# A change to a kernel

A Trainium2 kernel in raw Bass for eight cores. Each change is traced through the code before it is run; then its result is given, and at the end why.

## The inputs

The reference program's inputs, by name, type and shape, before any split over the cores:

~~~text
x: float32 [64, 256, 256]
ctx_1024: float32 [64, 120, 256]
mask_BxSxS2_bf1: bool [64, 256, 120]
g_xattn: float32 [1]
g_ffn: float32 [1]
L0_xattn_Wk: float32 [256, 256]
L0_xattn_bk: float32 [256]
L0_xattn_Wq: float32 [256, 256]
L0_xattn_bq: float32 [256]
L0_xattn_Wv: float32 [256, 256]
L0_xattn_bv: float32 [256]
L0_xattn_Wo: float32 [256, 256]
L0_xattn_bo: float32 [256]
L0_ffn_w_router: float32 [256, 16]
L0_ffn_w_fc: float32 [16, 256, 128]
L0_ffn_w_gate: float32 [16, 256, 128]
L0_ffn_w_proj: float32 [16, 128, 256]
~~~

## The kernel

This version passes the check below. Parts that the changes do not touch are left out, as marked.

~~~python
from contextlib import ExitStack
import numpy as np
import concourse.bass as bass
from concourse import mybir
F32 = mybir.dt.float32
F32R = mybir.dt.float32r
BF16 = mybir.dt.bfloat16
U8 = mybir.dt.uint8
U32 = mybir.dt.uint32
ACT = mybir.ActivationFunctionType
ALU = mybir.AluOpType
AX = mybir.AxisListType.X
# ... lines 13 to 15 left out
P = 128
HD = C // H
TT = T // P
CC = C // P
E, K, HE = 16, 2, 128
CAP = K * T // E
# ... lines 22 to 27 left out
MH = 8
BIG = float(2 ** 30)
EPS = 1e-5
SLOTS = E * CAP
QCH = SLOTS // P
EPC = P // CAP
# ... lines 34 to 39 left out
        self.sem, self.names = sem, names
    def upto(self, name, n=0):
        return n * len(self.names) + self.names.index(name) + 1
def build(nc, x, ctx_in, mask, g_x, g_f, Wk, bk, Wq, bq, Wv, bv, Wo, bo, w_r, w_fc, w_gate, w_proj,
          c_ident, c_upper, c_causal, c_iota, c_first, c_shift, out):
    st = ExitStack()
    with st:
        def sb(name, shape, dt=F32):
            return st.enter_context(nc.sbuf_tensor(name, shape, dt))
        def sem(name):
            return st.enter_context(nc.semaphore(name))
        def steps(name, names):
            return Steps(sem(name), names.split())
        wo = sb("wo", [P, CC, C])
        wq, wkv = sb("wq", [P, 2, CC, C], F32R), sb("wkv", [P, 2, CC, 2 * C], F32R)
        wr = sb("wr", [P, CC, 2 * E])
        wg, wf = sb("wg", [P, E, CC, HE]), sb("wf", [P, E, CC, HE])
        wp = sb("wp", [P, E, C])
        bqb, bkb, bvb, bob = (sb(n, [P, C]) for n in ("bqb", "bkb", "bvb", "bob"))
        tg_x, tg_f = sb("tg_x", [P, 1]), sb("tg_f", [P, 1])
# ... lines 60 to 64 left out
        iota = sb("iota", [P, CAP])
        first = sb("first", [P, E])
# ... lines 67 to 82 left out
        qscale = sb("qscale", [P, 2, TT])
# ... lines 84 to 106 left out
        prob, eq, p2, ohs, posd = (small(n) for n in "prob eq p2 ohs posd".split())
        glog = sb("glog", [P, GROUPS, TT, GB, E])
        pk, posc = small("pk"), small("posc")
        base = sb("base", [P, E])
        at, isum = sb("at", [P, TT, K, GB, E]), sb("isum", [P, TT, K, GB])
        idx = sb("idx", [P, GROUPS, TT, K, GB], U32)
        wk = sb("wk", [P, GROUPS, TT, K, GB])
        gm, gs, gr, wm1, m2, wm2 = (sb(n, [P, TT, GB]) for n in "gm gs gr wm1 m2 wm2".split())
        oh = sb("oh", [P, TT, K, GB, E], BF16)
        rk = sb("rk", [P, TT, K, GB, E])
        xh, xl = sb("xh", [P, GB, TT, C], F32R), sb("xl", [P, GB, TT, C], F32R)
        th = sb("th", [P, 2, 2, P])
        hid = sb("hid", [P, E, P])
        first_xnT = x1[:, LAST].rearrange("p t c -> p (t c)").rearrange("p (c t) -> p c t", c=CC)
        xe = work[:, :].rearrange("p (c e n) -> p c e n", c=CC, e=E)
        flat_rows = lambda a, n: a[:, :, :].rearrange("p a b -> p (a b)") if n == 2 else a[:, :, :, :].rearrange("p a b c -> p (a b c)")
        chunks = lambda a: a.rearrange("p (q c) -> p q c", q=QCH)
        by_expert = lambda a: a.rearrange("p (t e s) -> p t e s", t=TT, e=E)
        qcat_rows = qcat[:, :, :, :, :].rearrange("p t h r d -> p t (h r d)")
        disp = [by_expert(qcat_rows[:, j]) for j in range(2)]
        comb = [by_expert(xn2[:, 2 * m:2 * m + 2].rearrange("p b t c -> p (b t c)")) for m in range(COLLECTED)]
        kbd_rows = flat_rows(kbd, 2)
        combT = ([qT[:, 0:QCH], qT[:, QCH:2 * QCH]],
                 [chunks(kbd_rows[:, half * SLOTS * TT:(half + 1) * SLOTS * TT]) for half in range(2)])
        oe = ([chunks(flat_rows(xnT, 3)), chunks(flat_rows(kcat_all, 3))],
              [chunks(shiftq[:, :, :, :, :].rearrange("p a t f q -> p (a t f q)")), chunks(flat_rows(wq, 3))])
        staged_rows = sb("staged", [P, QCH, C])
        staged = (staged_rows[:, :, :], chunks(flat_rows(yu, 2)))
        x2T_rows = (staged_rows[:, :, :].rearrange("p q c -> p (q c)"), hid[:, E // 2:E, :].rearrange("p e n -> p (e n)"))
        x2T = [half[:, s * CC * T:(s + 1) * CC * T].rearrange("p (c t) -> p c t", c=CC) for half in x2T_rows for s in range(2)]
        in_dram = [nc.dram_tensor(f"outputs{n}", [SLOTS, C], F32, kind="Internal").ap() for n in range(GATHERED)]
        rows_of_entry = (xin, rows_qy, xb)
        ps = {f: [st.enter_context(nc.psum_tensor(f"ps_{f}{j}", [P, 512], F32)) for j in range(2)]
              for f in ("in", "max", "score", "out")}
        score_banks = ps["score"] + ps["max"]
        rank_bank = (ps["in"][1], ps["score"][0])
# ... lines 143 to 149 stand in the diff
        dve_c = steps("dve_c", "idents tbo")
        act_c = steps("act_c", "kv_hi q_hi gates shift")
        gps_c = steps("gps_c", "ones scales zeros kv_lo q_lo")
        pe_first = steps("pe_first", "k v")
        gps_r = steps("gps_r", "cast allow maskneg")
        gps_a = steps("gps_a", "veps rstd")
        gps_x = steps("gps_x", "xb")
        gps_d = steps("gps_d", "veps rstd")
        dve_r = steps("dve_r", "any row")
        dve_n = steps("dve_n", "stats aggr")
        dve_a = steps("dve_a", "xn xl kf klo qf qhi1 qlo0 qlo1")
        dve_k = steps("dve_k", "kTb")
        dve_v = steps("dve_v", "v")
        gps_l = steps("gps_l", "cl")
        act_l = steps("act_l", "cT")
        act_a = steps("act_a", "xnT khi qhi0 kTa qT0a qT0b qT1a qT1b")
        pe_a = steps("pe_a", "xnT kv q kTa kTb qT0a qT0b qT1a qT1b")
        pe_b = steps("pe_b", " ".join(f"max{u}" for u in range(8)) + " shT0 shT1")
        dve_b = steps("dve_b", " ".join(f"max{u}" for u in range(8)))
        act_b = steps("act_b", "shT0 shT1")
        pe_s = steps("pe_s", " ".join(f"s{u}" for u in range(8)))
        act_s = steps("act_s", " ".join(f"e{u}" for u in range(8)))
        pe_d = steps("pe_d", "pv0 pv1 yn0 yn1 yT wo x2T")
        act_d = steps("act_d", "yu0 yu1 yT x2T")
        pe_l, act_g, dve_gl = steps("pe_l", "lg turned"), steps("act_g", "lgT"), steps("dve_gl", "glog")
        dve_d = steps("dve_d", "rd0 rd1 y0 y1 x1 stats aggr xn2")
        act_h = steps("act_h", "xh")
        gps_h = steps("gps_h", "xl")
        of_pairs = lambda *ns: " ".join(" ".join(f"{n}{u}" for n in ns) for u in range(E // 2))
        of_entries = lambda *ns: " ".join(" ".join(f"{n[0]}{b}{n[1:]}" for n in ns) for b in range(GB))
        dve_t = steps("dve_t", "gm sub sc1 wm1 oh1 p2 m2 eq2 sc2 wm2 oh2 gs rk posd gr at slot sum idx w1 w2")
        dve_w = steps("dve_w", "ohs prob pk posc")
        act_t = steps("act_t", "gex")
        pe_t = steps("pe_t", "rk")
        dve_p = steps("dve_p", " ".join(f"disp{b}{t}" for b in range(GB) for t in range(TT)))
        dve_m = steps("dve_m", "xe31 " + of_pairs("ga", "hid"))
        act_m = steps("act_m", "xe00 xe01 xe10 xe11 xe20 xe21 xe30 " + of_pairs("th"))
        pe_m = steps("pe_m", " ".join(f"ds{b}0 ds{b}1" for b in range(GB)) + " " + of_pairs("gf"))
        pe_o = steps("pe_o", "pj0 pj1")
        act_o = steps("act_o", "oe0 oe1")
        dve_g = steps("dve_g", "first fin")
        dve_x = steps("dve_x", "take")
        gps_m = steps("gps_m", "comb")
        pe_w = steps("pe_w", "cT0 cT1")
        act_w = steps("act_w", "cT0 cT1")
        dve_l = steps("dve_l", "wl0 wl1")
        dve_o = steps("dve_o", "ol0 ol1")
        pe_c = steps("pe_c", "cl")
        dve_f = steps("dve_f", "fin")
        by_row = lambda w: w.rearrange("(c p) n -> p c n", p=P)
        staged_shift, staged_upper = work[:, 0:MH * S2], work[:, 1024:1024 + P]
        staged_k, staged_v, staged_q = (work[:, (4 + m) * CC * C:(5 + m) * CC * C].rearrange("p (c n) -> p c n", c=CC)
                                        for m in range(3))
        IDENT = [(ident[:, :], c_ident)]
        FIRST = [(staged_k, by_row(Wk)), (staged_v, by_row(Wv)), (staged_q, by_row(Wq))]
        BIASES = [(bkb[:, :], bk.partition_broadcast(P)), (bvb[:, :], bv.partition_broadcast(P)),
# ... lines 206 to 213 stand in the diff
                   (wp[:, :, :], w_proj.rearrange("e p c -> p e c"))]
        block = st.enter_context(nc.Block())
        @block.sync
        def _(sp):
            def load(n):
                sp.dma_start(xin[:, n], x[n].rearrange("(t p) c -> p t c", p=P)).then_inc(x_in[n], 16)
                sp.dma_start(msk[:, n], mask[n].rearrange("(t p) k -> p t k", p=P)).then_inc(m_in[n], 16)
                sp.dma_start(cin[:, n], ctx_in[n]).then_inc(c_in[n], 16)
            def store(n):
                sp.wait_ge(dve_g.sem, dve_g.upto("fin", n))
                sp.dma_start(out[n].rearrange("(t p) c -> p t c", p=P), x1[:, n]).then_inc(out_done, 16)
            def table(entries, landed):
                for dst, src in entries:
                    sp.dma_start(dst, src).then_inc(landed, 16)
            sp.dma_start(xin[:, 0], x[0].rearrange("(t p) c -> p t c", p=P)).then_inc(x_in[0], 16)
            table(IDENT, ident_in)
            sp.dma_start(cin[:, 0], ctx_in[0]).then_inc(c_in[0], 16)
            for weight, landed in zip(FIRST, (wk_in, wv_in, wq_in)):
                table([weight], landed)
            table(BIASES, biases_in)
# ... lines 234 to 239 stand in the diff
            for landed in (x_in, m_in, c_in):
                sp.wait_ge(landed[0], 16 * 2)
            table(EXPERTS[1:], experts_in)
            for n in range(GATHERED):
                sp.wait_ge(act_o.sem, act_o.upto("oe1", n))
                sp.dma_start(in_dram[n].rearrange("(q p) c -> p q c", p=P), staged[n % 2]).then_inc(staged_out[n % 2], 16)
                if n == GB - 1:
                    for b in range(2):
                        store(b)
            for n in range(2, GATHERED):
                store(n)
            sp.wait_ge(out_done, 16 * B)
        @block.gpsimd
        def _(gp):
            def allowed(b):
                s = b % 2
                gp.wait_ge(m_in[s], 16 * (b // 2 + 1))
                if b >= 1:
                    gp.wait_ge(dve_r.sem, dve_r.upto("any", b - 1))
                    gp.wait_ge(gps_r.sem, gps_r.upto("maskneg", b - 1))
                nc.gpsimd.tensor_tensor(held_gp[:, :], epst[:, :], power[:, :], ALU.mult)
                nc.gpsimd.tensor_copy(allow[:, :, :], msk[:, s]).then_inc(gps_r.sem, 1)
                gp.wait_ge(gps_r.sem, gps_r.upto("cast", b))
                nc.gpsimd.tensor_tensor(allow[:, :, :], allow[:, :, :], causal[:, :, :], ALU.mult).then_inc(gps_r.sem, 1)
            def mask_rows(b):
                s = b % 2
                gp.wait_ge(dve_r.sem, dve_r.upto("any", b))
                if b >= 2:
                    gp.wait_ge(pe_b.sem, pe_b.upto("shT1", b - 2))
                has = anyk[:, s].unsqueeze(2).broadcast_to([P, TT, S2])
# ... lines 270 to 273 left out
            def scale_in(b):
                gp.wait_ge(dve_n.sem, dve_n.upto("aggr", b))
                nc.gpsimd.tensor_tensor(veps[:, :], mv[:, :, 1], epst[:, :], ALU.add).then_inc(gps_a.sem, 1)
                gp.wait_ge(gps_a.sem, gps_a.upto("veps", b))
                nc.gpsimd.tensor_tensor(rstd[:, :], veps[:, :], power[:, :], ALU.pow).then_inc(gps_a.sem, 1)
# ... lines 279 to 281 left out
            def with_bias(b):
# ... lines 283 to 286 left out
                nc.gpsimd.tensor_tensor(xb[:, s], xin[:, s], bob[:, :].unsqueeze(1).broadcast_to([P, TT, C]),
                                        ALU.add).then_inc(gps_x.sem, 1)
            def scale_out(b):
                gp.wait_ge(dve_d.sem, dve_d.upto("aggr", b))
                nc.gpsimd.tensor_tensor(veps2[:, :], mv2[:, :, 1], epst[:, :], ALU.add).then_inc(gps_d.sem, 1)
# ... lines 292 to 296 left out
            def weigh(m):
                gp.wait_ge(dve_x.sem, dve_x.upto("take", m))
                for t in range(TT):
                    ins = nc.gpsimd.tensor_tensor(comb[m][:, t], comb[m][:, t], pk[:, t, GB - COLLECTED + m, :].unsqueeze(2)
                                                  .broadcast_to([P, E, CAP]), ALU.mult)
                ins.then_inc(gps_m.sem, 1)
            def gather(n):
                g, b, rows = n // GB, n % GB, rows_of_entry[n % 3]
                gp.wait_ge(dve_t.sem, dve_t.upto("idx", g))
                gp.wait_ge(staged_out[n % 2], 16 * (n // 2 + 1))
                if n >= 3:
                    gp.wait_ge(dve_g.sem, dve_g.upto("fin", n - 3))
                for t in range(TT):
                    for k in range(K):
                        nc.gpsimd.indirect_dma_start(rows[:, k, t, :], None, in_dram[n][:, :], bass.IndirectOffsetOnAxis(
                            ap=idx[:, g, t, k, b:b + 1], axis=0)).then_inc(rows_in[n % 3], 16)
            def step(b):
                prev, nxt, nxt2 = b >= 1, b + 1 < B, b + 2 < B
                if nxt2:
                    allowed(b + 2)
                if prev:
                    scale_out(b - 1)
                if nxt:
                    with_bias(b + 1)
                if nxt2:
                    scale_in(b + 2)
                if 2 <= b < GB + 2:
                    low_half(b - 2)
                if nxt2:
                    mask_rows(b + 2)
                    low_context(b + 2)
            nc.gpsimd.memset(ones[:, :], 1.0).then_inc(gps_c.sem, 1)
            nc.gpsimd.memset(power[:, :], -0.5)
            nc.gpsimd.memset(epst[:, :], EPS).then_inc(gps_c.sem, 1)
# ... lines 331 to 340 stand in the diff
            scale_in(1)
            allowed(1)
            low_context(1)
            gp.wait_ge(act_c.sem, act_c.upto("kv_hi"))
            nc.gpsimd.tensor_tensor(wkv[:, 1, :, 0:C], staged_k, wkv[:, 0, :, 0:C], ALU.subtract)
            nc.gpsimd.tensor_tensor(wkv[:, 1, :, C:2 * C], staged_v, wkv[:, 0, :, C:2 * C], ALU.subtract).then_inc(gps_c.sem, 1)
            gp.wait_ge(act_c.sem, act_c.upto("q_hi"))
            nc.gpsimd.tensor_tensor(wq[:, 1], staged_q, wq[:, 0], ALU.subtract).then_inc(gps_c.sem, 1)
            mask_rows(1)
            gp.wait_ge(dve_c.sem, dve_c.upto("tbo"))
            with_bias(0)
            for b in range(B + 1):
                step(b)
            for b in range(GB, B):
                low_half(b)
            for n in range(GB - 1):
                gather(n)
            for m in range(COLLECTED):
                weigh(m)
            for n in range(GB - 1, GATHERED):
                gather(n)
        @block.scalar
        def _(act):
            def load(n):
                s, b = n % 2, n - 2
                act.wait_ge(gps_x.sem, gps_x.upto("xb", b))
                act.dma_start(xin[:, s], x[n].rearrange("(t p) c -> p t c", p=P)).then_inc(x_in[s], 16)
                act.wait_ge(gps_r.sem, gps_r.upto("cast", b))
                act.dma_start(msk[:, s], mask[n].rearrange("(t p) k -> p t k", p=P)).then_inc(m_in[s], 16)
                if b == 0:
                    act.wait_ge(pe_first.sem, pe_first.upto("v"))
                else:
                    act.wait_ge(gps_l.sem, gps_l.upto("cl", b - 1))
                act.dma_start(cin[:, s], ctx_in[n]).then_inc(c_in[s], 16)
            def store(m):
                act.wait_ge(dve_f.sem, dve_f.upto("fin", m))
                n = GATHERED + m
                act.dma_start(out[n].rearrange("(t p) c -> p t c", p=P), x1[:, n]).then_inc(out_done, 16)
            def split_context(b):
                act.wait_ge(c_in[b % 2], 16 * (b // 2 + 1))
                if b >= 2:
                    act.wait_ge(pe_a.sem, pe_a.upto("kv", b - 1))
                nc.scalar.copy(cT[:, 0], cin[:, b % 2]).then_inc(act_l.sem, 1)
            def inputs_turned(b):
                act.wait_ge(pe_a.sem, pe_a.upto("xnT", b))
                nc.scalar.copy(xnT[:, 0] if b else first_xnT,
                               ps["in"][0][:, :].rearrange("p (c t) -> p c t", c=CC)).then_inc(act_a.sem, 1)
            def split_k(b):
                act.wait_ge(dve_a.sem, dve_a.upto("kf", b))
                nc.scalar.copy(kcat[:, :, 0:2, :], kf[:, :].rearrange("p (h d) -> p h d", h=H).unsqueeze(2)
                               .broadcast_to([S2, H, 2, HD])).then_inc(act_a.sem, 1)
            def split_q(b):
                act.wait_ge(dve_a.sem, dve_a.upto("qf", b))
                nc.scalar.activation(qcat[:, 0, :, 0:4:2, :], qf[:, 0, :].rearrange("p (h d) -> p h d", h=H)
                                     .unsqueeze(2).broadcast_to([P, H, 2, HD]), ACT.Copy,
                                     scale=qscale[:, b % 2, 0:1]).then_inc(act_a.sem, 1)
            def shifts(b):
                for f in range(H // MH):
                    act.wait_ge(pe_b.sem, pe_b.upto(f"shT{f}", b))
                    nc.scalar.copy(shiftT[:, f, :], ps["max"][f][:, 0:T]).then_inc(act_b.sem, 1)
            def exps(b, units):
                for u in units:
                    act.wait_ge(pe_s.sem, pe_s.upto(f"s{u}", b))
                    nc.scalar.activation(pT[0:S2, 2 * u:2 * u + 2, :], score_banks[u % 4][0:S2, :]
                                         .rearrange("p (h t) -> p h t", h=2), ACT.Exp).then_inc(act_s.sem, 1)
            def turn_k(b):
                act.wait_ge(pe_a.sem, pe_a.upto("kTa", b))
                blk = ps["score"][0][:, 0:4 * S2].rearrange("p (g k) -> p g k", g=4)
                nc.scalar.copy(kbd[0:QK, 0:8:2, 0:S2], blk[0:QK])
                nc.scalar.copy(kbd[QK:P, 1:8:2, 0:S2], blk[QK:P]).then_inc(act_a.sem, 1)
            def turn_q(b, t):
                for f in range(2):
                    act.wait_ge(pe_a.sem, pe_a.upto(f"qT{t}{'ab'[f]}", b))
                    nc.scalar.copy(qT[:, 4 * f:4 * f + 4, t * P:(t + 1) * P],
                                   ps["in"][f][:, :].rearrange("p (g t) -> p g t", g=4)).then_inc(act_a.sem, 1)
            def values(b, f):
                act.wait_ge(pe_d.sem, pe_d.upto(f"pv{f}", b))
                nc.scalar.copy(yu[:, 2 * f:2 * f + 2, :],
                               ps["out"][f][:, :].rearrange("p (g t) -> p g t", g=2)).then_inc(act_d.sem, 1)
            def heads_turned(b):
                act.wait_ge(pe_d.sem, pe_d.upto("yT", b))
                nc.scalar.copy(yT[:, :, :], ps["out"][0][:, :].rearrange("p (c t) -> p c t", c=CC)).then_inc(act_d.sem, 1)
            def norm_turned(b):
                act.wait_ge(pe_d.sem, pe_d.upto("x2T", b))
                nc.scalar.copy(x2T[b % GB], ps["out"][0][:, :].rearrange("p (c t) -> p c t", c=CC)).then_inc(act_d.sem, 1)
            def logits_out(g):
                act.wait_ge(pe_l.sem, pe_l.upto("lg", g))
# ... lines 428 to 436 left out
            def slots_filled(g, b):
                for c in range(CC if b < GB - 1 else 1):
                    act.wait_ge(pe_m.sem, pe_m.upto(f"ds{b}{c}", g))
                    nc.scalar.copy(xe[:, c, :, b * CAP:(b + 1) * CAP], slot_banks[b % 2][c][:, :]
# ... lines 441 to 471 left out
            def step(b):
# ... lines 473 to 475 left out
                if b == 0:
                    act.wait_ge(shift_in, 16 * len(SHIFT))
# ... lines 478 to 491 left out
                if nxt:
                    split_q(b + 1)
# ... lines 494 to 498 left out
                if prev and cur:
                    norm_turned(b - 1)
                if cur:
                    exps(b, range(4, 8))
                if b == GB:
                    logits_out(0)
                if nxt:
                    turn_k(b + 1)
                if cur:
                    values(b, 0)
                if nxt:
                    turn_q(b + 1, 0)
                if cur:
                    values(b, 1)
                if nxt:
                    turn_q(b + 1, 1)
                if b + 2 < B:
                    split_context(b + 2)
                if b == GB + 1:
                    exponentials(0)
            act.wait_ge(gps_c.sem, gps_c.upto("scales"))
            nc.scalar.activation(held_act[:, :], power[:, 0:1], ACT.Copy)
            inputs_turned(0)
            split_k(0)
            act.wait_ge(wk_in, 16)
            nc.scalar.copy(wkv[:, 0, :, 0:C], staged_k)
            act.wait_ge(wv_in, 16)
            nc.scalar.copy(wkv[:, 0, :, C:2 * C], staged_v).then_inc(act_c.sem, 1)
            act.wait_ge(wq_in, 16)
            nc.scalar.copy(wq[:, 0], staged_q).then_inc(act_c.sem, 1)
            split_context(1)
# ... lines 530 to 540 stand in the diff
            for n in range(GB - 1):
                outputs(n)
            for b in range(GB):
                slots_filled(1, b)
            outputs(GB - 1)
            gates(1)
            for n in range(GB, B):
                outputs(n)
                if n == GATHERED:
                    weights_turned(1)
            for m in range(COLLECTED):
                store(m)
        @block.vector
        def _(dve):
            V = nc.vector
            heads = lambda a: a.rearrange("p (h d) -> p h d", h=H)
            def moments(b, src, st_, mv_, done):
                for t in range(TT):
                    ins = V.bn_stats(st_[:, t, :], src[:, t, :])
                ins.then_inc(done.sem, 1)
                dve.wait_ge(done.sem, done.upto("stats", b))
                V.memset(held[:, :], 0.0)
                for t in range(TT):
                    ins = V.bn_aggr(mv_[:, t, :], st_[:, t, :])
                ins.then_inc(done.sem, 1)
            def normed(src, mv_, rs_, dst):
                for t in range(TT):
                    ins = V.tensor_scalar(dst[:, t, :], src[:, t, :], mv_[:, t, 0:1], rs_[:, t:t + 1],
                                          ALU.subtract, ALU.mult)
                return ins
            def moments_in(b):
# ... lines 572 to 579 left out
            def rows(b):
# ... lines 581 to 584 left out
                V.tensor_reduce(anyk[:, s], allow[:, :, :], AX, ALU.max).then_inc(dve_r.sem, 1)
                dve.wait_ge(dve_r.sem, dve_r.upto("any", b))
                V.tensor_scalar(qscale[:, s], anyk[:, s], HD ** -0.5, None, ALU.mult).then_inc(dve_r.sem, 1)
# ... lines 588 to 599 left out
            def bias_k(b):
# ... lines 601 to 606 left out
                V.tensor_tensor(kf[:, :], bank[0:S2, 0:C], bkb[0:S2, :], ALU.add).then_inc(dve_a.sem, 1)
            def bias_v(b):
# ... lines 609 to 611 left out
                V.tensor_tensor(vext[:, b % 2, :, 0:HD], heads(bank[0:S2, C:2 * C]), heads(bvb[0:S2, :]),
                                ALU.add).then_inc(dve_v.sem, 1)
# ... lines 614 to 617 left out
            def bias_q(b):
                dve.wait_ge(pe_a.sem, pe_a.upto("q", b))
                V.tensor_tensor(qf[:, :, :], ps["in"][1][:, :].rearrange("p (t c) -> p t c", t=TT),
                                bqb[:, :].unsqueeze(1).broadcast_to([P, TT, C]), ALU.add).then_inc(dve_a.sem, 1)
            def split_q(b):
                dve.wait_ge(dve_r.sem, dve_r.upto("row", b))
                scale = qscale[:, b % 2, 1:2]
                dve.wait_ge(dve_a.sem, dve_a.upto("qf", b))
                V.tensor_scalar(qcat[:, 1, :, 0:4:2, :], heads(qf[:, 1, :]).unsqueeze(2).broadcast_to([P, H, 2, HD]),
                                scale, None, ALU.mult).then_inc(dve_a.sem, 1)
                for t in range(TT):
                    if t:
                        dve.wait_ge(dve_a.sem, dve_a.upto("qhi1", b))
                    else:
                        dve.wait_ge(act_a.sem, act_a.upto("qhi0", b))
                    for r in (1, 3):
                        ins = V.scalar_tensor_tensor(qcat[:, t, :, r, :], heads(qf[:, t, :]), qscale[:, b % 2, t:t + 1],
                                                     qcat[:, t, :, 0, :], ALU.mult, ALU.subtract)
                    ins.then_inc(dve_a.sem, 1)
# ... lines 637 to 641 left out
            def heads_normed(b):
# ... lines 643 to 646 left out
                for t in range(TT):
                    dve.wait_ge(dve_d.sem, dve_d.upto(f"rd{t}", b))
                    V.tensor_tensor(heads(y[:, t, :]), yh[t][:, :, 0:HD],
                                    rden[:, t, :].unsqueeze(2).broadcast_to([P, H, HD]), ALU.mult).then_inc(dve_d.sem, 1)
            def residual(b):
                dve.wait_ge(pe_d.sem, pe_d.upto("wo", b))
                dve.wait_ge(gps_x.sem, gps_x.upto("xb", b))
                V.scalar_tensor_tensor(x1[:, b], ps["out"][1][:, :].rearrange("p (t c) -> p t c", t=TT), tg_x[:, 0:1],
                                       xb[:, b % 2], ALU.mult, ALU.add).then_inc(dve_d.sem, 1)
# ... lines 656 to 668 left out
            early = first[:, :].unsqueeze(1).broadcast_to([P, TT * GB, E])
            rows_of = lambda a: a.rearrange("p t b e -> p (t b) e")
            tiles_of = lambda a: a.rearrange("p t b e -> p t (b e)")
            def choose_first(g):
# ... lines 673 to 677 left out
                V.scalar_tensor_tensor(rows_of(eq[:, :, :, :]), rows_of(glog[:, g]), 0.0, early, ALU.is_equal,
                                       ALU.mult).then_inc(dve_t.sem, 1)
# ... lines 680 to 683 left out
            def choose_second(g):
                dve.wait_ge(dve_t.sem, dve_t.upto("oh1", g))
                dve.wait_ge(act_t.sem, act_t.upto("gex", g))
                V.scalar_tensor_tensor(tiles_of(p2[:, :, :, :]), tiles_of(oh[:, :, 0]), -2.0, tiles_of(prob[:, :, :, :]),
                                       ALU.mult, ALU.add).then_inc(dve_t.sem, 1)
# ... lines 689 to 693 left out
                V.tensor_tensor(rows_of(eq[:, :, :, :]), rows_of(eq[:, :, :, :]), early, ALU.mult).then_inc(dve_t.sem, 1)
# ... lines 695 to 698 left out
                V.tensor_reduce(gs[:, :, :], prob[:, :, :, :], AX, ALU.add).then_inc(dve_t.sem, 1)
            def positions(g):
                dve.wait_ge(pe_t.sem, pe_t.upto("rk", g))
                flat = lambda a: a.rearrange("p t k b e -> p (t k b e)")
                V.tensor_tensor(flat(rk[:, :, :, :, :]), flat(oh[:, :, :, :, :]), rank_bank[g][:, 0:TT * K * GB * E],
                                ALU.mult).then_inc(dve_t.sem, 1)
                dve.wait_ge(dve_t.sem, dve_t.upto("rk", g))
                V.tensor_tensor(posd[:, :, :, :], rk[:, :, 0], rk[:, :, 1], ALU.add).then_inc(dve_t.sem, 1)
# ... lines 707 to 711 left out
            def indices(g):
                rows = lambda a: a.rearrange("p t k b e -> p (t k b) e")
                V.tensor_tensor(rows(at[:, :, :, :, :]), rows(oh[:, :, :, :, :]),
                                base[:, :].unsqueeze(1).broadcast_to([P, TT * K * GB, E]), ALU.mult).then_inc(dve_t.sem, 1)
                flat = lambda a: a.rearrange("p t k b e -> p (t k b e)")
                dve.wait_ge(dve_t.sem, dve_t.upto("at", g))
                V.scalar_tensor_tensor(flat(at[:, :, :, :, :]), flat(rk[:, :, :, :, :]), float(CAP), flat(at[:, :, :, :, :]),
                                       ALU.min, ALU.add).then_inc(dve_t.sem, 1)
                dve.wait_ge(dve_t.sem, dve_t.upto("slot", g))
                V.tensor_reduce(isum[:, :, :, :].rearrange("p t k b -> p (t k b)"), rows(at[:, :, :, :, :]), AX,
                                ALU.add).then_inc(dve_t.sem, 1)
                dve.wait_ge(dve_t.sem, dve_t.upto("sum", g))
                V.tensor_copy(idx[:, g], isum[:, :, :, :]).then_inc(dve_t.sem, 1)
                V.tensor_scalar(wk[:, g, :, 0], gr[:, :, :], tg_f[:, 0:1], None, ALU.mult).then_inc(dve_t.sem, 1)
                V.scalar_tensor_tensor(wk[:, g, :, 1], gr[:, :, :], tg_f[:, 0:1], m2[:, :, :], ALU.mult,
                                       ALU.mult).then_inc(dve_t.sem, 1)
            def weights():
                g = GROUPS - 1
                V.tensor_tensor(ohs[:, :, :, :], oh[:, :, 0], oh[:, :, 1], ALU.add).then_inc(dve_w.sem, 1)
                V.tensor_tensor(prob[:, :, :, :], prob[:, :, :, :], per_e(gr), ALU.mult).then_inc(dve_w.sem, 1)
                dve.wait_ge(dve_w.sem, dve_w.upto("prob"))
                V.tensor_tensor(pk[:, :, :, :], prob[:, :, :, :], ohs[:, :, :, :], ALU.mult).then_inc(dve_w.sem, 1)
                V.tensor_scalar(posc[:, :, :, :], posd[:, :, :, :], float(CAP), None, ALU.min).then_inc(dve_w.sem, 1)
            slot = iota[:, :].unsqueeze(1).broadcast_to([P, E, CAP])
            def dispatch(g, b):
# ... lines 737 to 743 left out
                for t in range(TT):
                    V.tensor_tensor(disp[b % 2][:, t], slot, posd[:, t, b, :].unsqueeze(2)
                                    .broadcast_to([P, E, CAP]), ALU.is_equal).then_inc(dve_p.sem, 1)
            def taken(m):
                dve.wait_ge(dve_w.sem, dve_w.upto("posc"))
                dve.wait_ge(gps_h.sem, gps_h.upto("xl", LAST))
                for t in range(TT):
                    ins = V.tensor_tensor(comb[m][:, t], slot, posc[:, t, GB - COLLECTED + m, :].unsqueeze(2)
                                          .broadcast_to([P, E, CAP]), ALU.is_equal)
                ins.then_inc(dve_x.sem, 1)
            def slots_filled(g):
                b, c = GB - 1, CC - 1
                dve.wait_ge(pe_m.sem, pe_m.upto(f"ds{b}{c}", g))
                V.tensor_copy(xe[:, c, :, b * CAP:(b + 1) * CAP], slot_banks[b % 2][c][:, :]
                              .rearrange("p (e s) -> p e s", e=E)).then_inc(dve_m.sem, 1)
            def hidden(g, u):
                gate, lin = (hidden_banks[u % 4][:, :].rearrange("p (e m n) -> p e m n", e=2, m=2)[:, :, m, :]
                             for m in range(2))
                dve.wait_ge(act_m.sem, act_m.upto(f"th{u}", g))
                V.scalar_tensor_tensor(th[:, u % 2], th[:, u % 2], 1.0, gate, ALU.add, ALU.mult).then_inc(dve_m.sem, 1)
                dve.wait_ge(dve_m.sem, dve_m.upto(f"ga{u}", g))
                V.scalar_tensor_tensor(hid[:, 2 * u:2 * u + 2, :], th[:, u % 2], 0.5, lin,
                                       ALU.mult, ALU.mult).then_inc(dve_m.sem, 1)
            def low_weights(m):
                for f in range(2):
                    dve.wait_ge(act_w.sem, act_w.upto(f"cT{f}", m))
                    hi, lo = (half[:, 2 * f:2 * f + 2, :] for half in combT[m])
                    V.tensor_tensor(lo, ps["max"][f][:, :].rearrange("p (q t) -> p q t", q=2), hi,
                                    ALU.subtract).then_inc(dve_l.sem, 1)
            def low_outputs(m):
                for f in range(2):
                    dve.wait_ge(act_o.sem, act_o.upto(f"oe{f}", GATHERED + m))
                    hi, lo = (half[:, 2 * f:2 * f + 2, :] for half in oe[m])
                    V.tensor_tensor(lo, ps["out"][f][:, :].rearrange("p (q c) -> p q c", q=2), hi,
                                    ALU.subtract).then_inc(dve_o.sem, 1)
            def add_rows(n):
                rows = rows_of_entry[n % 3]
                dve.wait_ge(rows_in[n % 3], 16 * TT * K * (n // 3 + 1))
                for k in range(K):
                    if k:
                        dve.wait_ge(dve_g.sem, dve_g.upto("first", n))
                    for t in range(TT):
                        ins = V.scalar_tensor_tensor(x1[:, n, t, :], rows[:, k, t, :], wk[:, n // GB, t, k, n % GB:n % GB + 1],
                                                     x1[:, n, t, :], ALU.mult, ALU.add)
                    ins.then_inc(dve_g.sem, 1)
            def final(m):
                n = GATHERED + m
# ... lines 791 to 800 stand in the diff
                prev, cur, nxt, nxt2 = b >= 1, b < B, b + 1 < B, b + 2 < B
                if cur:
                    maxima(b, (0, 1))
                if nxt:
# ... lines 805 to 811 stand in the diff
                    heads_normed(b - 1)
                if nxt:
                    bias_k(b + 1)
                    bias_v(b + 1)
                if cur:
                    maxima(b, (4, 5))
                    maxima(b, (6, 7))
                if nxt:
                    split_k(b + 1)
                if prev and cur:
                    residual(b - 1)
                if nxt:
                    bias_q(b + 1)
                if nxt2:
                    rows(b + 2)
                if prev and cur:
                    norm_again(b - 1)
                if nxt:
                    split_q(b + 1)
                if nxt2:
                    moments_in(b + 2)
                if b == LAST:
                    positions(0)
                    for e in range(2):
                        dispatch(0, e)
                if nxt:
                    turn_k(b + 1)
                if b == GB:
# ... lines 840 to 845 stand in the diff
                    choose_second(0)
            dve.wait_ge(gps_c.sem, gps_c.upto("scales"))
            moments_in(0)
            norm_in(0)
            dve.wait_ge(ident_in, 16 * len(IDENT))
            V.tensor_copy(ident_r[:, :], ident[:, :])
# ... lines 852 to 861 stand in the diff
            norm_in(1)
            for b in range(B):
                step(b)
            step(B)
            dispatch(0, 2)
            dispatch(0, 3)
            slots_filled(0)
            residual(LAST)
            norm_again(LAST)
            for u in range(E // 2):
                hidden(0, u)
                if u == 0:
                    sums(0)
                    indices(0)
                if u == 3:
                    logits(GROUPS - 1)
                    choose_first(1)
                if u == 5:
                    choose_second(1)
            positions(1)
            for b in range(GB):
                dispatch(1, b)
                if b == 1:
                    sums(1)
                    indices(1)
                    weights()
                if b >= GB - COLLECTED:
                    taken(b - GB + COLLECTED)
            slots_filled(1)
            for u in range(E // 2):
                hidden(1, u)
# ... lines 893 to 906 left out
        def _(pe):
# ... lines 908 to 926 left out
            def keep_warm(n):
                for _ in range(n):
                    mm(ps["max"][0][:, :].rearrange("p (a b) -> p a b", b=P), ones[:, :],
                       ones[:, :].unsqueeze(1).broadcast_to([P, 4, P]), start=True, stop=True)
# ... lines 931 to 956 left out
            def turn_q(b, t):
                pe.wait_ge(dve_a.sem, dve_a.upto(f"qlo{t}", b))
                if b:
                    pe.wait_ge(dve_v.sem, dve_v.upto("v", b))
                for f in range(2):
                    if t:
                        pe.wait_ge(act_a.sem, act_a.upto(f"qT0{'ab'[f]}", b))
                    for g in range(4):
                        ins = tr(ps["in"][f][:, g * P:(g + 1) * P].bitcast(F32R),
                                 flat(qcat[:, t])[:, (4 * f + g) * P:(4 * f + g + 1) * P], ident_r[:, :])
                    ins.then_inc(pe_a.sem, 1)
# ... lines 968 to 1035 left out
            def attend(b):
                pe.wait_ge(act_d.sem, act_d.upto("yT", b))
                for t in range(TT):
                    for c in range(CC):
                        ins = mm(ps["out"][1][:, t * C:(t + 1) * C], yT[:, c, t * P:(t + 1) * P], wo[:, c, :],
# ... lines 1041 to 1049 left out
            def logits(g):
                pe.wait_ge(act_d.sem, act_d.upto("x2T", g * GB + GB - 1))
                for c in range(CC):
                    for b in range(GB):
                        ins = mm(ps["out"][1][2 * E * b:2 * E * (b + 1), 0:T], wr[:, c, :], x2T[b][:, c, :],
# ... lines 1055 to 1099 left out
            def hidden(g, u):
                if u == 0:
                    pe.wait_ge(experts_in, 16 * len(EXPERTS))
# ... lines 1103 to 1123 left out
            def outputs(n):
                g, b = n // GB, n % GB
                for f in range(2):
# ... lines 1127 to 1134 left out
                    for e in range(8 * f, 8 * f + 8):
                        j, q = e % EPC, e // EPC
                        ins = mm(ps["out"][f][j * CAP:(j + 1) * CAP, (q % 2) * C:(q % 2 + 1) * C],
                                 hid[:, e, b * CAP:(b + 1) * CAP], wp[:, e, :], start=True, stop=True)
# ... lines 1139 to 1148 left out
            def step(b):
# ... lines 1150 to 1175 left out
                scores(b, range(6))
                if prev:
                    turn_normed(b - 1)
                scores(b, range(6, 8))
                if b == GB:
                    logits(0)
                if nxt:
                    turn_k(b + 1)
                if b == GB:
                    turn_logits(0)
                values(b, 0)
                if nxt:
                    turn_q(b + 1, 0)
                values(b, 1)
                if nxt:
                    turn_q(b + 1, 1)
            pe.wait_ge(gps_c.sem, gps_c.upto("ones"))
            keep_warm(8)
            turn_inputs(0)
            keep_warm(2)
            pe.wait_ge(act_a.sem, act_a.upto("xnT", 0))
            pe.wait_ge(wq_in, 16)
            for t in range(TT):
                for c in range(CC):
                    ins = mm(ps["in"][1][:, t * C:(t + 1) * C], first_xnT[:, c, t * P:(t + 1) * P], staged_q[:, c, :],
                             start=c == 0, stop=c == CC - 1)
            ins.then_inc(pe_a.sem, 2)
            turn_k(0)
            pe.wait_ge(wv_in, 16)
            project_first(staged_v, 1).then_inc(pe_first.sem, 1)
# ... lines 1206 to 1212 stand in the diff
            heads_turned(LAST)
            dispatch(0, 1)
            turn_heads(LAST)
            dispatch(0, 2)
            dispatch(0, 3)
            attend(LAST)
            for u in range(E // 2):
                hidden(0, u)
                if u == 1:
                    turn_normed(LAST)
                if u == 2:
                    logits(GROUPS - 1)
                if u == 3:
                    turn_logits(GROUPS - 1)
            for n in range(GB - 1):
                outputs(n)
                if n == 0:
                    rank(1)
            for b in range(GB):
                dispatch(1, b)
            outputs(GB - 1)
            for u in range(E // 2):
                hidden(1, u)
                if u == 5:
                    turn_weights(0)
            for n in range(GB, B):
                outputs(n)
                if n == GATHERED:
                    turn_weights(1)
            for m in range(COLLECTED):
# ... lines 1243 to 1247 left out
def _constants():
# ... lines 1249 to 1254 left out
    return {
        "c_ident": np.eye(P, dtype=np.float32),
        "c_upper": (n[:, None] <= n[None, :]).astype(np.float32),
        "c_causal": (np.arange(S2)[None, None, :] <= tokens).astype(np.float32),
        "c_iota": np.broadcast_to(np.arange(1, CAP + 1, dtype=np.float32), (P, CAP)).copy(),
        "c_first": np.broadcast_to(np.arange(E, 0, -1).astype(np.float32), (P, E)).copy(),
        "c_shift": shift.reshape(P, MH * S2),
    }
def kernel(**inputs):
# ... lines 1264 to 1266 left out
    shared, split = _constants(), {}
    for name in _INS:
# ... lines 1269 to 1272 left out
        (split if name in _BY_BATCH else shared)[f"in_{name}"] = a
    per_core = [{**{n: a[B * c:B * (c + 1)] for n, a in split.items()}, **shared} for c in range(CORES)]
# ... lines 1275 to 1280 left out
~~~

## The check

Each version is built for the chip and then run in the instruction-level simulator with its race detector on. The run must end, and the outputs must be finite and agree with the reference within bounds. A version can fail by a data race, a semaphore race, a deadlock, NaN or inf, wrong values, a read of memory that it has not written, or a refusal by the build. The simulator fills memory that was never written with NaN and refuses most reads of bytes that still belong to an earlier tile. The race detector takes semaphore waits and drains, with what follows from them, as order. Queue order serves between TensorE's matmuls and transposes, except in the row-tile case below; on another engine it does not order a compute instruction's write after an earlier compute instruction's read, whatever the distance. It also counts as data races, when nothing orders them, two engines on one PSUM bank and 32-partition quadrant, reads included; two matmuls from different row tiles of one tiling mode into one bank and quadrant; and two Pool instructions in which different Q7 cores both read or both write the same 16 partitions, the cores being counted from each operand's start partition. A wait on an engine's compute instruction covers its earlier compute instructions. Most reads of SBUF or PSUM bytes last written under another tensor's name are refused, padding included.

## Change 1, to the kernel above

~~~diff
--- before.py
+++ after.py
@@ -143,7 +143,7 @@
         slot_banks = (ps["in"], ps["max"])
         hidden_banks = ps["score"] + ps["in"]
         ident_in, wk_in, wv_in, wq_in, biases_in = (sem(n) for n in "ident_in wk_in wv_in wq_in biases_in".split())
-        causal_in, shift_in, back_in, experts_in = (sem(n) for n in "causal_in shift_in back_in experts_in".split())
+        causal_in, shift_in, gates_in, back_in, experts_in = (sem(n) for n in "causal_in shift_in gates_in back_in experts_in".split())
         x_in, c_in, m_in = ([sem(f"{n}{j}") for j in range(2)] for n in ("x_in", "c_in", "m_in"))
         staged_out, rows_in = ([sem(f"{n}{j}") for j in range(m)] for n, m in (("staged_out", 2), ("rows_in", 3)))
         out_done = sem("out_done")
@@ -206,8 +206,9 @@
                   (bqb[:, :], bq.partition_broadcast(P))]
         CAUSAL = [(causal[:, :, :], c_causal)]
         SHIFT = [(staged_shift, c_shift)]
-        BACK = [(tg_x[:, :], g_x.partition_broadcast(P)), (tg_f[:, :], g_f.partition_broadcast(P)),
-                (bob[:, :], bo.partition_broadcast(P)), (wo[:, :, :], by_row(Wo)), (wr[:, :, 0:E], by_row(w_r)),
+        GATES = [(tg_x[:, :], g_x.partition_broadcast(P)), (tg_f[:, :], g_f.partition_broadcast(P)),
+                 (bob[:, :], bo.partition_broadcast(P))]
+        BACK = [(wo[:, :, :], by_row(Wo)), (wr[:, :, 0:E], by_row(w_r)),
                 (staged_upper, c_upper), (iota[:, :], c_iota), (first[:, :], c_first)]
         EXPERTS = [(wg[:, :, :, :], w_gate.rearrange("e (c p) h -> p e c h", p=P)),
                    (wf[:, :, :, :], w_fc.rearrange("e (c p) h -> p e c h", p=P)),
@@ -234,6 +235,7 @@
             sp.dma_start(msk[:, 0], mask[0].rearrange("(t p) k -> p t k", p=P)).then_inc(m_in[0], 16)
             table(CAUSAL, causal_in)
             load(1)
+            table(GATES, gates_in)
             table(SHIFT, shift_in)
             table(BACK, back_in)
             table(EXPERTS[:1], experts_in)
@@ -331,10 +333,10 @@
             gp.wait_ge(gps_c.sem, gps_c.upto("scales"))
             nc.gpsimd.memset(vext[:, :, :, HD + 1:2 * HD], 0.0)
             nc.gpsimd.memset(vext[:, :, :, HD:HD + 1], 1.0)
-            scale_in(0)
             nc.gpsimd.memset(wr[:, :, E:2 * E], 0.0)
             nc.gpsimd.memset(kbd[:, :, :].bitcast(F32), 0.0)
             nc.gpsimd.memset(maskneg[:, :, :, S2:SP2], -1.0).then_inc(gps_c.sem, 1)
+            scale_in(0)
             gp.wait_ge(causal_in, 16 * len(CAUSAL))
             allowed(0)
             mask_rows(0)
@@ -530,11 +532,11 @@
             split_q(0)
             act.wait_ge(gps_c.sem, gps_c.upto("zeros"))
             turn_k(0)
-            act.wait_ge(back_in, 16 * len(BACK))
+            for t in range(TT):
+                turn_q(0, t)
+            act.wait_ge(gates_in, 16 * len(GATES))
             nc.scalar.activation(tg_x[:, :], tg_x[:, :], ACT.Tanh)
             nc.scalar.activation(tg_f[:, :], tg_f[:, :], ACT.Tanh).then_inc(act_c.sem, 1)
-            for t in range(TT):
-                turn_q(0, t)
             for b in range(B + 1):
                 step(b)
             gates(0)
@@ -791,10 +793,12 @@
                 dve.wait_ge(pe_c.sem, pe_c.upto("cl", m))
                 V.scalar_tensor_tensor(x1[:, n], ps["in"][m][:, :].rearrange("p (t c) -> p t c", t=TT),
                                        tg_f[:, 0:1], x1[:, n], ALU.mult, ALU.add).then_inc(dve_f.sem, 1)
-            def constants():
+            def tables():
                 dve.wait_ge(back_in, 16 * len(BACK))
                 V.tensor_copy(upper[:, :], staged_upper)
                 V.tensor_scalar(base[:, :], first[:, :], -float(CAP), float(E * CAP - 1), ALU.mult, ALU.add)
+            def gated_bias():
+                dve.wait_ge(gates_in, 16 * len(GATES))
                 dve.wait_ge(act_c.sem, act_c.upto("gates"))
                 V.tensor_scalar(bob[:, :], bob[:, :], tg_x[:, 0:1], None, ALU.mult).then_inc(dve_c.sem, 1)
             def step(b):
@@ -805,7 +809,7 @@
                     low_inputs(b + 1)
                 if b == 0:
                     rows(1)
-                    constants()
+                    gated_bias()
                 if cur:
                     maxima(b, (2, 3))
                 if prev:
@@ -840,6 +844,8 @@
                     logits(0)
                 if nxt2:
                     norm_in(b + 2)
+                if b == 0:
+                    tables()
                 if b == GB + 1:
                     choose_first(0)
                 if b == GB + 2:
@@ -852,10 +858,10 @@
             V.tensor_scalar(bigident[:, :], ident[:, :], BIG, None, ALU.mult).then_inc(dve_c.sem, 1)
             bias_k(0)
             split_k(0)
+            bias_q(0)
             rows(0)
+            split_q(0)
             moments_in(1)
-            bias_q(0)
-            split_q(0)
             dve.wait_ge(gps_c.sem, gps_c.upto("zeros"))
             turn_k(0)
             bias_v(0)
@@ -1206,7 +1212,6 @@
             keep_warm(3)
             for t in range(TT):
                 turn_q(0, t)
-            keep_warm(5)
             for b in range(B):
                 step(b)
             dispatch(0, 0)
~~~

### Trace

**Step 1. The hunks in order.**
- Line 143: one more DMA semaphore, `gates_in`.
- Line 206: `BACK` is cut in two. `GATES` holds `tg_x`, `tg_f`, `bob`; `BACK` keeps `wo`, `wr`, `staged_upper`, `iota`, `first`.
- Line 234: SP issues `table(GATES, gates_in)` after `load(1)`, before `SHIFT`.
- Line 331: on Pool, `scale_in(0)` moves behind the memsets of `wr`, `kbd`, `maskneg` and the "zeros" increment.
- Line 530: on ScalarE, `turn_q(0, t)` comes before the two Tanh instructions, which wait on `gates_in` instead of `back_in`.
- Lines 791, 805, 840: `constants()` is split into `gated_bias()` at the old place and `tables()` late in step 0.
- Line 852: on VectorE, `bias_q(0)` now stands before `rows(0)`, and `split_q(0)` before `moments_in(1)`.
- Line 1206: `keep_warm(5)` is dropped on TensorE.

**Step 2. Semaphore counts.** `GATES` has 3 entries, so `gates_in` reaches 48, and both waits ask for `16 * len(GATES)` = 48. `BACK` has 5 entries, so 80, and `tables()` asks for 80. All increments of each are needed for its wait, so no subset can satisfy it. `act_c` is "kv_hi q_hi gates shift"; the Tanh increment is still the third, ahead of step 0's shift work. Counts agree.

**Step 3. Does anything lose its wait on `back_in`?** ScalarE no longer waits on it. `wo` is read by `attend(0)` behind `act_d.upto("yT", b)`. That yT is a turn of `y`, which `heads_normed(0)` writes on VectorE in step 1. `tables()` runs late in step 0, so VectorE has passed `dve.wait_ge(back_in, 16 * len(BACK))` before it produces y0 and y1. The PE wait on y stands in left-out lines, but y must be waited for by any reader on another engine. `wr` is read later still, in `logits`, whose `x2T` wait descends from `norm_again`, behind the same point.

`staged_upper` lies in `work`, which `xe` later overwrites. `slots_filled` on ScalarE waits for `pe_m` ds, which stems from the VectorE `disp` writes, queued after `tables()`; a wait on those covers the earlier read. `upper`, `base`, `iota` and `first` first serve in routing at step GB and after, behind VectorE increments issued later than `tables()`. This part holds on the printed lines.

**Step 4. The gates.** `tg_x` and `tg_f` land under `gates_in`; ScalarE waits 48 and rewrites them. `gated_bias()` waits `gates_in` for `bob` and `act_c` "gates" for `tg_x`, then increments "tbo". Pool waits for "tbo" before `with_bias(0)`. Later readers of `tg_f` on VectorE come after the "gates" wait.

Can the later Tanh close a cycle? VectorE reaches `gated_bias()` inside step 0. Tanh needs `turn_q(0, 1)` on ScalarE, which needs PE's `turn_q(0, 1)`, which needs `qlo1` of entry 0, made in VectorE's preamble. PE's t=1 also needs `qT0a` and `qT0b`, which ScalarE makes just before. None of it needs VectorE's step 0, so no cycle appears.

**Step 5. Pool order.** `scale_in(0)` waits for `dve_n` aggr(0), from `moments_in(0)`, which waits only for "scales" and inputs. "zeros" now fires earlier, and its increment still follows all the memsets. Nothing printed takes "zeros" as a sign that `rstd` is ready; `rstd` has its own step in `gps_a`. The next `scale_in(1)` waits for aggr(1), which VectorE makes after `norm_in(0)`, so `veps` and `rstd` are not overwritten early. The memsets touch neither `veps` nor `rstd`. Nothing wrong there.

**Step 6. VectorE reorder, counts.** `dve_a` is "xn xl kf klo qf qhi1 qlo0 qlo1". The new order gives kf, klo, qf, then `rows(0)` on `dve_r`, then qhi1, qlo0, qlo1. The order within `dve_a` is unchanged. `bias_q(0)` waits for `pe_a` "q" = 3; PE's `ins.then_inc(pe_a.sem, 2)` after xnT gives 1 + 2 = 3. That matmul waits only for xnT and `wq_in`, so `bias_q(0)` need not wait for `rows(0)`.

**Step 7. Who depended on `rows(0)` standing before `bias_q(0)`?** `rows` writes the scale:
`V.tensor_scalar(qscale[:, s], anyk[:, s], HD ** -0.5, None, ALU.mult).then_inc(dve_r.sem, 1)`.
Two engines read `qscale`. VectorE's `split_q` begins with `dve.wait_ge(dve_r.sem, dve_r.upto("row", b))`, so that reader is closed.

ScalarE's `split_q`, printed whole, has one wait:
`act.wait_ge(dve_a.sem, dve_a.upto("qf", b))`
and then an `ACT.Copy` with `scale=qscale[:, b % 2, 0:1]`. It has no `dve_r` wait. Its order after the write of `qscale` came from "qf" being a later VectorE instruction than "row", since a wait on an instruction covers the earlier ones.

Entry 0 by hand, after the change: qf is the fifth `dve_a` step, so ScalarE waits for `dve_a` >= 5. VectorE reaches 5 at the end of `bias_q(0)`. Only then does it enter `rows(0)`, reduce `allow` into `anyk`, and write `qscale[:, 0]`. ScalarE may therefore read `qscale[:, 0, 0:1]` while VectorE has not written it.

Entry 1: `rows(1)` runs in step 0 right before `gated_bias()`, and `bias_q(1)` comes later in that step, so qf(1) covers it. Last entry: `rows(LAST)` is called at step LAST-2 and `bias_q(LAST)` at step LAST-1; covered. Only entry 0 is open.

**Step 8. Could another ScalarE wait close it?** Before `split_q(0)`, ScalarE's preamble waits on: `gps_c` "scales"; xnT of entry 0; kf of entry 0, which is before `rows(0)`; `wk_in`, `wv_in`, `wq_in`; and, through `split_context(1)`, `c_in[1]` >= 16. The DMA for `cin[:, 1]` is issued by SP in `load(1)`, and the printed SP lines ahead of it wait on nothing from VectorE. The "zeros" wait stands after `split_q(0)` and is Pool's anyway. No `dve_r` step, and no later `dve_a` step, is passed first. The `c_in[1]` wait may delay ScalarE enough that the value has usually been written, yet that is timing, and the Trainium skill's architecture page says the engines run in parallel and synchronise only through semaphores.

**Step 9. The remaining place.** `keep_warm(5)` carried no wait or increment and wrote only `ps["max"][0]`; dropping it removes no order. The PE's `turn_q(0, t)` writes `ps["in"]` after `qlo{t}`, which follows `bias_q(0)`'s bank read.

**Step 10. Forecast.** One fault stands: ScalarE's `split_q(0)` reads `qscale[:, 0, 0:1]` with no order after VectorE's write in `rows(0)`. The missing order exists on every schedule, so the race detector should report it. If the schedule lets ScalarE run ahead, the bytes would be unwritten NaN, but that depends on timing and ranks below the race. The splits of `BACK` and the Pool move look sound. A data race on `qscale` is expected.

Verdict before the run: it fails with a data race (chance of passing: 4 in 100).

### Result

The version failed with a data race.

~~~text
RaceCondition: Single-core race (core 0)
WRITE(qscale) without proper synchronization with prior op READ(qscale) which is Activation instruction #8, but this WRITE is only synchronized with Activation instructions through #3.
Prior Instruction I-442 : ACT Activation wait:S[dve_a]>=5 out=[dt.float32r@qcat_set:[[2048, 128], [32, 32], [1, 16]]] in=[dt.float32@rows_qy_set:[[1024, 128], [16, 16], [0, 2], [1, 16]], 0, dt.float32@qscale_set:[[4, 128], [1, 1]], 0] func=ActivationFunctionType.Copy  update:S[act_a]++1
Current Instruction I-1032 : DVE TensorScalarPtr wait:S[dve_r]>=1 out=[dt.float32@qscale_set:[[4, 128], [1, 2]]] in=[dt.float32@anyk_set:[[4, 128], [1, 2]], 0.25] op0=AluOpType.mult reverse0=False op1=AluOpType.bypass reverse1=False apply_transpose=False is_tensor_scalar_addr=False is_scalar_tensor_tensor=False is_tensor_tensor_scan=False negate_second_output=False  update:S[dve_r]++1
~~~

## Trying a fix

Step 7 found this fault. I-442 is ScalarE's split_q(0): its dve_a>=5 is qf, and it reads qscale[:, 0, 0:1]. I-1032 is the write in rows(0), synchronized only through Activation #3, short of #8. A wait on "row" keeps bias_q(0) early.

~~~diff
--- before.py
+++ after.py
@@ -393,4 +393,5 @@
                                .broadcast_to([S2, H, 2, HD])).then_inc(act_a.sem, 1)
             def split_q(b):
+                act.wait_ge(dve_r.sem, dve_r.upto("row", b))
                 act.wait_ge(dve_a.sem, dve_a.upto("qf", b))
                 nc.scalar.activation(qcat[:, 0, :, 0:4:2, :], qf[:, 0, :].rearrange("p (h d) -> p h d", h=H)
~~~

For entry 0 the new wait asks for dve_r >= 2, which only the qscale write supplies, so the read follows it. Later entries already have that order. On the printed lines rows(0) needs Pool's mask and nothing from ScalarE's split_q(0), so no cycle is expected. No memory is added. The remaining risk is a second fault in the moved loads or left-out lines that this race hid. Chance of passing: 88 in 100.

The patched version failed with a data race.

~~~text
RaceCondition: Single-core race (core 0)
WRITE(work) without proper synchronization with prior op WRITE(work) that updates back_in to 48, but this WRITE only waited on back_in >= 0. The prior op is SDMA packets on HWDGE queue of SP (qSPDynamicHW) engines 0,1,2,3,4,5,6,7,8,9,10,11,12,13,14,15 (#20 on engine 0).
Prior Instruction I-72 :  SP DMACopy out=[dt.float32@work_set+1024:[[4096, 128], [1, 128]]] in=[dt.float32@c_upper_set:[[128, 128], [1, 128]]] queue=qSPDynamicHW mode=Copy oob_is_err=True cce_op=AluOpType.bypass single_packet=False ant_dge_precooked=True  update:S[back_in]+=16
Current Instruction I-483 : ACT Activation wait:S[pe_s]>=3 out=[dt.float32@work_set+1024:[[4096, 120], [1, 512]]] in=[dt.float32@ps_max0_set:[[512, 120], [1, 512]], 0, 1, 0] func=ActivationFunctionType.Exp  update:S[act_s]++1
~~~

### A second try, on top of the first

The qscale race no longer shows; the run now reports another fault. The `staged_upper` DMA, third in `BACK` (`back_in` to 48), and an Exp both write `work` from element 1024; the Exp waits `pe_s` >= 3, thus s2 of entry 0. Unit 2 starts at head 4, so `pT` likely lies in `work`: 4 * 256 = 1024. Before the change ScalarE waited on `back_in` before its Tanhs, and `constants()` copied `staged_upper` before `maxima(0, (2, 3))`. The change moved that wait to `gates_in` and the copy into `tables()`, late in step 0. A bare wait would leave the copy reading overwritten bytes. Both landing and copy must precede the Exp. Moving `staged_upper` into `GATES` and its copy into `gated_bias()` supplies both and leaves the other loads late.

~~~diff
--- before.py
+++ after.py
@@ -208,7 +208,7 @@
         SHIFT = [(staged_shift, c_shift)]
         GATES = [(tg_x[:, :], g_x.partition_broadcast(P)), (tg_f[:, :], g_f.partition_broadcast(P)),
-                 (bob[:, :], bo.partition_broadcast(P))]
+                 (bob[:, :], bo.partition_broadcast(P)), (staged_upper, c_upper)]
         BACK = [(wo[:, :, :], by_row(Wo)), (wr[:, :, 0:E], by_row(w_r)),
-                (staged_upper, c_upper), (iota[:, :], c_iota), (first[:, :], c_first)]
+                (iota[:, :], c_iota), (first[:, :], c_first)]
         EXPERTS = [(wg[:, :, :, :], w_gate.rearrange("e (c p) h -> p e c h", p=P)),
                    (wf[:, :, :, :], w_fc.rearrange("e (c p) h -> p e c h", p=P)),
@@ -797,8 +797,8 @@
             def tables():
                 dve.wait_ge(back_in, 16 * len(BACK))
-                V.tensor_copy(upper[:, :], staged_upper)
                 V.tensor_scalar(base[:, :], first[:, :], -float(CAP), float(E * CAP - 1), ALU.mult, ALU.add)
             def gated_bias():
                 dve.wait_ge(gates_in, 16 * len(GATES))
+                V.tensor_copy(upper[:, :], staged_upper)
                 dve.wait_ge(act_c.sem, act_c.upto("gates"))
                 V.tensor_scalar(bob[:, :], bob[:, :], tg_x[:, 0:1], None, ALU.mult).then_inc(dve_c.sem, 1)
~~~

GATES now reaches 64 and BACK 64, and every wait uses len. ScalarE passes gates_in before its first Exp, and VectorE copies upper at its old place ahead of maxima(0, (2, 3)), whose order to unit 2 already served. Only this entry of BACK is staged in work. Left-out readers of wo, wr, iota or first that leaned on ScalarE's old back_in wait remain the risk. Chance of passing: 86 in 100.

The patched version passed the check.

The run confirms the two repairs together; the patched version was not run on a chip. The patch cures both faults. The `dve_r` wait adds no order for later entries. What it gives up is part of the split: the Tanhs and `bob` now wait for the `c_upper` load as well. A semaphore of its own for that load, awaited before the copy in `gated_bias()`, would be another repair. That `pT` lies in `work` was inferred; its declaration is in left-out lines.

## Why change 1 failed

The check's rule decides the first fault: a wait on an engine's compute instruction covers its earlier compute instructions, not its later ones. In the passing kernel `rows(0)` stood before `bias_q(0)`, so ScalarE's wait on qf covered the scale without naming it. Entry 0 alone lost that cover, since every later entry runs `rows` before its `bias_q`.

The second fault turns on two orders. Bytes that a DMA writes may be overwritten only once that DMA is known complete, here by its full semaphore count, and a staged table may be overwritten only after its copy has read it. ScalarE's old wait on `back_in` gave the first. The copy's place in `constants()`, ahead of the maxima of units 2 and 3, gave the second, through left-out waits. The message reports only the loss of the first; the loss of the second is read from the code, where the copy in `tables()` comes late in step 0.

A chip could be harmed by the first fault: the Trainium skill's architecture page says that engines synchronise only through semaphores, so the scale can be read before it is written (not run).

The trace in hindsight. The forecast was right about the failure and its kind. Step 7 decided it, and step 8 closed the other ScalarE waits: its seven waits belong to the seven ScalarE instructions ahead of the message's #8. The counts in steps 6 and 7 recount correctly.

Step 3 missed the second fault. It named `xe` as what later overwrites `staged_upper` and concluded "This part holds on the printed lines". The second run shows an Exp of step 0 writing those bytes of `work`, long before `xe` is filled. The step noted that ScalarE no longer waits on `back_in`, but it followed the readers of the loaded tables and, of the later writers of the bytes they are staged in, only `xe`. The Exp's output `pT` is declared in left-out lines, so the printed code alone did not show the overlap. Step 10's "The splits of `BACK` and the Pool move look sound" is therefore false for the split of `BACK`; the first race hid it. The passing run reported nothing against the Pool move.

Step 8's guess that the value "has usually been written" was hedged. The first message lists the read as the prior operation, so in that simulated run the read came first; how often that happens on a chip is not shown. The message says nothing of the NaN of step 10.

To carry over. When a producer is moved behind an instruction that another engine waits on, look for reads and writes on that other engine that relied on the old queue order. When a wait on a load is dropped or a copy out of staging is moved later, look also for every writer that reuses the staging bytes, not only for readers of the loaded data.
